# A change to a kernel

A Trainium2 kernel in raw Bass. Each change is traced through the code before it is run; then its result is given, and at the end why.

## The inputs

From the reference program:

~~~python
kernel_name = 'mk_gps_d2_gnn_r8_21a7ee'
~~~

The reference program's inputs, by name, type and shape:

~~~text
x: float32 [1250, 512]
src: int32 [20000]
dst: int32 [20000]
edge_attr_8: float32 [20000, 8]
L0_gnn_ln_g: float32 [512]
L0_gnn_ln_b: float32 [512]
L0_gnn_Wq: float32 [512, 512]
L0_gnn_bq: float32 [512]
L0_gnn_Wk: float32 [512, 512]
L0_gnn_bk: float32 [512]
L0_gnn_Wv: float32 [512, 512]
L0_gnn_bv: float32 [512]
L0_gnn_W1: float32 [512, 512]
L0_gnn_b1: float32 [512]
L0_gnn_W2: float32 [512, 512]
L0_gnn_b2: float32 [512]
L0_mix_Wqkv: float32 [1536, 512]
L0_mix_Wout: float32 [512, 512]
L0_mix_bout: float32 [512]
L0_ffn_Wg: float32 [512, 8]
L0_ffn_bg: float32 [8]
L0_ffn_W1: float32 [8, 512, 256]
L0_ffn_b1: float32 [8, 256]
L0_ffn_W2: float32 [8, 256, 512]
L0_ffn_b2: float32 [8, 512]
L1_gnn_W1l: float32 [512, 512]
L1_gnn_b1l: float32 [512]
L1_gnn_W1r: float32 [512, 512]
L1_gnn_W2l: float32 [512, 512]
L1_gnn_b2l: float32 [512]
L1_gnn_W2r: float32 [512, 512]
L1_gnn_ln1_w: float32 [512]
L1_gnn_ln1_b: float32 [512]
L1_gnn_ln2_w: float32 [512]
L1_gnn_ln2_b: float32 [512]
L1_mix_Wq: float32 [512, 512]
L1_mix_Wk: float32 [512, 512]
L1_mix_Wv: float32 [512, 512]
L1_mix_Wo: float32 [512, 512]
L1_mix_bo: float32 [512]
L1_mix_proj: float32 [266, 64]
L1_ffn_Wg: float32 [512, 16]
L1_ffn_bg: float32 [16]
L1_ffn_We: float32 [16, 512, 512]
L1_ffn_be: float32 [16, 512]
~~~

## The kernel

This version passes the check below. Parts that the changes do not touch are left out, as marked.

~~~python
from collections import namedtuple
from contextlib import ExitStack
import concourse.bass as bass
from concourse import mybir
import numpy as np
P = 128
N = 1250
D = 512
E = 20000
H = 8
HD = D // H
NT = 10
NP = NT * P
LAST = N - (NT - 1) * P
KC = D // P
GRP = [(0, 4), (4, 4), (8, 2)]
CH = [(0, 512), (512, 512), (1024, 256)]
EP = 125
# ... lines 19 to 25 left out
M = 266
MC = [(0, 128), (128, 128), (256, 10)]
# ... lines 28 to 62 left out
    return c, np.broadcast_to(np.arange(NP, dtype=np.float16), (P, NP)).copy()
class Build:
# ... lines 65 to 67 left out
    def over(self, name, new, shape, dt=F32, words=0):
        return self.nc.alloc_sbuf_tensor_at(f"s{self.stage}_{new}", shape, dt, offset=self.where[name] + 4 * words)
# ... lines 70 to 72 left out
        def sb(name, shape, dt=F32):
            self.where[name] = -(-nc.sbuf_base // 32) * 32
            return ctx.enter_context(nc.sbuf_tensor(f"s{n}_{name}", shape, dt))
# ... lines 76 to 84 left out
    def semaphore(self, name):
# ... lines 86 to 89 left out
    def link(ins):
        n[0] += 1
        ins.then_inc(sem, 1)
        eng.wait_ge(sem, n[0])
# ... lines 94 to 96 left out
        self.pe, self.banks, self.full, self.free, self.n = pe, banks, full, free, 0
    def take(self):
        n, k = self.n, len(self.banks)
        self.n += 1
        if n >= k:
            self.pe.wait_ge(self.free, n - k + 1)
        return self.banks[n % k]
    def done(self, ins):
        ins.then_inc(self.full, 1)
class Emptier:
    def __init__(self, eng, banks, full, free):
        self.eng, self.banks, self.full, self.free, self.n = eng, banks, full, free, 0
    def take(self):
        self.n += 1
        self.eng.wait_ge(self.full, self.n)
        return self.banks[(self.n - 1) % len(self.banks)]
    def done(self, ins):
        ins.then_inc(self.free, 1)
    def all_done(self):
        self.eng.wait_ge(self.free, self.n)
def product(nc, dst, lhs, rhs, first=True, last=True):
# ... lines 118 to 124 left out
def chunks(w, c0=0, cw=D):
    return [w[:, c, c0:c0 + cw] for c in range(w.shape[1])]
def transposes(nc, fill, rows, ident, t0, nt, c):
    dst = fill.take()
    for t in range(nt):
        last = nc.tensor.transpose(dst[:, t * P:(t + 1) * P], rows[:, t0 + t, c * P:(c + 1) * P], ident)
    fill.done(last)
class Norm:
# ... lines 133 to 135 left out
    def stats(self, link, rows, stats_sem):
# ... lines 137 to 153 left out
    def apply(self, out, rows, t):
        return self.nc.scalar.activation(out[:, t, :], rows[:, t, :], ACT.Identity, scale=self.ln[:, 1, t:t + 1],
                                         bias=self.ln[:, 2, t:t + 1])
class RowNorm:
# ... lines 158 to 160 left out
    def stats(self, dve, link, rows, n):
# ... lines 162 to 176 left out
        return self.nc.scalar.activation(out, rows, ACT.Identity, scale=self.ln[:, n % 4, 2:3], bias=self.ln[:, n % 4, 3:4])
# ... lines 178 to 181 left out
def prepare(b, top):
    nc, a = b.nc, b.a
    psb, _, _ = b.tools(top, "")
    b.cst = psb("cst", [P, 1056 + BITS])
# ... lines 186 to 188 left out
    b.cols = psb("cols", [P, 28])
# ... lines 190 to 198 left out
    cst = b.cst
    ident = cst[:, 0:128]
    b.sort = top.enter_context(ExitStack())
    psb, _, so = b.tools(b.sort, "scattered")
# ... lines 203 to 208 left out
    with ExitStack() as ctx:
        sb, ps, s = b.tools(ctx, "cst_in iota_in x_in ids_in ew_in gb_in zeroed stats roots root2 scaled xn tp tp_free onehot "
                                "chain_v counted offs_ps based pairs mm mm_free ids rec_ready pad_ready zero_in "
                                "pad_out kv_sb consts lnb")
# ... lines 213 to 228 left out
        bias = sb("bias", [P, 2, D])
# ... lines 230 to 233 left out
        before = sb("before", [EP, EP], BF16)
# ... lines 235 to 240 left out
        bank = [ps(f"bank{i}", [P, D]) for i in range(8)]
# ... lines 242 to 298 left out
        def _(act):
            n = [0]
            def take():
                n[0] += 1
                act.wait_ge(s.tp, n[0])
                return bank[(n[0] - 1) % 4]
# ... lines 305 to 319 left out
            for t in range(NT):
                nc.scalar.activation(xn[:, t, :], b.R0[:, t, :], ACT.Identity, scale=ln[:, 1, t:t + 1],
                                     bias=ln[:, 2, t:t + 1]).then_inc(s.xn, 1)
            act.wait_ge(s.gb_in, 16)
            for t0, nt in GRP:
                for c in range(KC):
                    src = take()
                    cols = slice(t0 * P, (t0 + nt) * P)
# ... lines 328 to 444 left out
            def take():
                n[0] += 1
                if n[0] > 4:
                    pe.wait_ge(s.tp_free, n[0] - 4)
                return bank[(n[0] - 1) % 4]
# ... lines 450 to 508 left out
def linear_attention(b, top):
    nc, a, cst = b.nc, b.a, b.cst
    ident = cst[:, 0:128]
    with ExitStack() as ctx:
        sb, ps, s = b.tools(ctx, "fa fa_free fd fd_free kmax kexp qsub qexp qn v_in krow qT_in ctx_in cv ca "
                                "dst_oh dst_ps dst_sb deg_out deg_in degmax q_in")
# ... lines 515 to 527 left out
        cx = sb("cx", [P, KC, P])
# ... lines 529 to 541 left out
        bank = [ps(f"bank{i}", [P, D]) for i in range(8)]
# ... lines 543 to 636 left out
        def _(act):
# ... lines 638 to 649 left out
            for m in range(KC):
                act.wait_ge(s.kmax, m + 1)
                nc.scalar.activation(kT[:, m, 0:N], kT[:, m, 0:N], ACT.Exp, bias=nmax[:, m:m + 1],
                                     accum_out=ksum[:, m:m + 1]).then_inc(s.kexp, 1)
# ... lines 654 to 736 left out
def edge_scores(b, top):
    nc, a = b.nc, b.a
    psb, _, _ = b.tools(top, "")
# ... lines 740 to 742 left out
    b.den = psb("den", [P, NT, 3 * H])
    b.fold = top.enter_context(ExitStack())
    psb, _, _ = b.tools(b.fold, "")
# ... lines 746 to 748 left out
    psb, _, _ = b.tools(b.mid, "")
# ... lines 750 to 754 left out
    with ExitStack() as ctx:
        sb, ps, s = b.tools(ctx, "loaded loaded1 qh ql identb zeroed ids idsT dist away ohT qe prod red wv_in vs vs_free v_sb")
# ... lines 757 to 774 left out
        recs, W, cst = b.recs, b.W, b.cst
# ... lines 776 to 903 left out
def edge_softmax(b, top):
    nc, cst = b.nc, b.cst
    G = ST // 16
    with ExitStack() as ctx:
        sb, ps, s = b.tools(ctx, "c srep_s tpw tps evac ends sel selc carried squared minus back spread tb fin less fw fw_free row1")
# ... lines 909 to 913 left out
        T = sb("T", [P, G, P])
        M = [sb(f"M{q}", [P, G, P]) for q in range(2)]
# ... lines 916 to 924 left out
        bank = [ps(f"sb{i}", [P, D]) for i in range(8)]
        W, recs = b.W, b.recs
        ident = cst[:, 0:128]
# ... lines 928 to 936 left out
        def _(dve):
# ... lines 938 to 984 left out
            def subtract(n):
# ... lines 986 to 1064 left out
def edge_sums(b, top):
    nc = b.nc
    with ExitStack() as ctx:
        sb, ps, s = b.tools(ctx, "zeroed made0 made1 oh0 oh1 used ready kept counts rounded stored split cv")
# ... lines 1069 to 1125 left out
        def _(pe):
            for t, g in groups_of(b, pe):
# ... lines 1128 to 1133 left out
                den = acc[:, bass.ds(g & 1, 1), 2, 256:256 + 3 * H].rearrange("p s w -> p (s w)") if t else acc[:, 0, 2, 256:256 + 3 * H]
# ... lines 1135 to 1178 left out
def attention_out(b, top):
    nc, a, cst = b.nc, b.a, b.cst
    ident = cst[:, 0:128]
    b.route = top.enter_context(ExitStack())
    psb, _, _ = b.tools(b.route, "")
# ... lines 1184 to 1189 left out
    with ExitStack() as ctx:
        sb, ps, s = b.tools(ctx, "fa fa_free fd fd_free fv fv_half fv_free lg lg_free pf pf_free b_in listed routed g_in normed biased stats sd scaled xf cv cp "
                                "consts expd shifted sums hot inv rows stored kept w12h w12l woh wol wo_used mixh mixl vTl")
# ... lines 1193 to 1198 left out
        sb("gap", [P, 112])
# ... lines 1200 to 1203 left out
        bias = b.over("wr_in", "bias", [P, 2, D])
        mixh, mixl = b.over("wr_in", "mixh", [P, KC, P], F32R, D), b.over("xnT", "mixl", [P, KC, NP], F32R)
        rden = b.over("wr_in", "rden", [P, NT, H], F32, 2 * D)
# ... lines 1207 to 1209 left out
        ix8, two, mp = sb("ix8", [P, 8], U32), b.over("wr_in", "two", [P, NT, 2, EXP0], F32, 2 * D + 160), sb("mp", [P, 2, EXP0])
# ... lines 1211 to 1215 left out
        ends = sb("ends", [P, 2])
# ... lines 1217 to 1229 left out
        bank = [ps(f"bank{i}", [P, D]) for i in range(8)]
        _, _, z = b.tools(ctx, "xt xts hid hb gel ht hts sec ysb wl_in")
# ... lines 1232 to 1234 left out
        over = lambda name, shape, words: b.over("xnT", name, shape, F32, words)
# ... lines 1236 to 1249 left out
        def _(sp):
# ... lines 1251 to 1255 left out
            sp.dma_start(bg[:, :], bcast(a["L0_ffn_bg"])).then_inc(s.g_in, 16)
# ... lines 1257 to 1260 left out
            for t in range(NT):
# ... lines 1262 to 1265 left out
                sp.wait_ge(s.xf, t + 1)
# ... lines 1267 to 1279 left out
        def _(pool):
# ... lines 1281 to 1284 left out
            def mixed(t):
# ... lines 1286 to 1290 left out
                nc.gpsimd.tensor_tensor(mixl[:, :, t * P:(t + 1) * P], x, mixh[:, :, :], ALU.subtract).then_inc(s.mixl, 1)
            def biased(t):
                nc.gpsimd.tensor_tensor(R0[:, t, :], R0[:, t, :], bias[:, 0, :], ALU.add).then_inc(s.biased, 1)
# ... lines 1294 to 1307 left out
        def _(dve):
# ... lines 1309 to 1311 left out
            def weigh(t):
                v.tensor_tensor(vals[:, t, :].rearrange("p (h d) -> p h d", h=H), vals[:, t, :].rearrange("p (h d) -> p h d", h=H),
                                rden[:, t, :].unsqueeze(2).broadcast_to([P, H, HD]), ALU.mult).then_inc(s.normed, 1)
# ... lines 1315 to 1320 left out
            for c in range(KC):
                dve.wait_ge(s.w12h, c + 1)
                v.tensor_tensor(w12l[:, c, :], b.w12[:, c, :], w12h[:, c, :], ALU.subtract).then_inc(s.w12l, 1)
# ... lines 1324 to 1338 left out
            for c in range(KC):
                dve.wait_ge(s.woh, c + 1)
                v.tensor_tensor(wol[:, c, :], wo[:, c, :], woh[:, c, :], ALU.subtract).then_inc(s.wol, 1)
# ... lines 1342 to 1347 left out
            def choose(t):
                dve.wait_ge(s.lg, t + 1)
                if t == 0:
                    dve.wait_ge(s.g_in, 32)
# ... lines 1352 to 1358 left out
                if t == NT - 1:
                    link(v.tensor_tensor(late[:, :], two[:, t, 0, :], two[:, t, 1, :], ALU.add))
                    v.tensor_scalar(both[:, t, :], late[:, :], ends[:, 0:1], None, ALU.mult).then_inc(s.sums, 1)
                else:
                    v.tensor_tensor(both[:, t, :], two[:, t, 0, :], two[:, t, 1, :], ALU.add).then_inc(s.sums, 1)
# ... lines 1364 to 1447 left out
            v.tensor_tensor(lgs[:, :, :], lgs[:, :, :], top8[:, :, 0:1].broadcast_to([P, NT, EXP0]), ALU.subtract).then_inc(s.shifted, 1)
# ... lines 1449 to 1479 left out
        def _(act):
# ... lines 1481 to 1494 left out
            for t in range(NT + 1):
                if t:
                    norm.apply(act, vals[:, t - 1, :], R0[:, t - 1, :], t - 1).then_inc(s.xf, 1)
# ... lines 1498 to 1504 left out
            nc.scalar.activation(lgs[:, :, :], lgs[:, :, :], ACT.Exp).then_inc(s.expd, 1)
            nc.scalar.activation(b.best[:, :, :], b.best[:, :, :], ACT.Exp).then_inc(s.expd, 1)
# ... lines 1507 to 1532 left out
        def _(pe):
# ... lines 1534 to 1546 left out
            def counts(t):
                pe.wait_ge(s.sums, t + 1)
# ... lines 1549 to 1553 left out
            for t in range(2):
                pe.wait_ge(s.normed, t + 1)
# ... lines 1556 to 1558 left out
            pe.wait_ge(s.g_in, 32)
            for t in range(NT + 2):
# ... lines 1561 to 1566 left out
                if t < NT:
                    dst = fd.take()
                    pe.wait_ge(s.mixl, t + 1)
                    xh, xl = chunks(mixh, 0, P), tile(mixl, t)
                    product(nc, dst[:, :], xh + xl + xh, chunks(woh) * 2 + chunks(wol), last=False).then_inc(s.wo_used, 1)
                    pe.wait_ge(s.fv_free, t + 1)
                    xh, xl = chunks(vTh[t % 2], 0, P), chunks(vTl[t % 2], 0, P)
                    fd.done(product(nc, dst[:, :], xh + xl + xh, chunks(w12h) * 2 + chunks(w12l), first=False))
                if t + 2 < NT:
                    pe.wait_ge(s.normed, t + 3)
                    turn(fv, t + 2)
                if 1 <= t <= NT:
                    pe.wait_ge(s.xf, t)
# ... lines 1580 to 1645 left out
def sage(b, top):
    nc, a, cst = b.nc, b.a, b.cst
    ident = cst[:, 0:128]
    with ExitStack() as ctx:
        sb, ps, s = b.tools(ctx, "fa fa_free fy fy_half fy_free fd fd_free stats sd scaled xn z_in hn hw hb h1 cv  "
                                "mid at_in w_in b_in lnv_in x3a wv_in wk_in whi wll wrl xf xlo x_out xh xl wvh wvl wkh wkl fv fv_free b2_in c24 cbt cbs b_hi b_st bb bbs acc")
# ... lines 1652 to 1656 left out
        xhi = [sb(f"xhi{i}", [P, KC, P], F32R) for i in range(2)]
        xlo = [b.over("xnT", f"xlo{i}", [P, KC, P], F32R, (8 + i) * D) for i in range(2)]
# ... lines 1659 to 1666 left out
        bank = [ps(f"bank{i}", [P, D]) for i in range(8)]
        R0, xn, xnT, AT = b.R0, b.vals, b.xnT, b.AT
        GB = 4
        g_in = [b.semaphore(f"g_in{i}") for i in range(GB)]
# ... lines 1671 to 1677 left out
        T = [P, KC, NP]
        xh, xl = b.xh, b.xl = b.over("h", "xh", T, F32R), b.over("xnT", "xl", T, F32R)
        wv, wvl = b.over("w_reg", "wv", [P, KC, D]), b.over("w_reg", "wvl", [P, KC, D], F32R)
        wvh = sb("wvh", [P, KC, D], F32R)
        xf = b.over("wvh", "xf", [P, KC, P])
# ... lines 1683 to 1694 left out
        def _(sp):
# ... lines 1696 to 1719 left out
            sp.wait_ge(s.xlo, NT)
            for i, (c0, cw) in enumerate(CH):
                sp.dma_start(xnT[:, :, c0:c0 + cw], xT_dram[:, :, c0:c0 + cw]).then_inc(xT_in[i], 16)
# ... lines 1723 to 1725 left out
        def _(pe):
# ... lines 1727 to 1757 left out
            def parts(fill, t, high, low):
                pe.wait_ge(s.fa_free, NT + t + 1)
                pe.wait_ge(s.xlo, t + 1)
# ... lines 1761 to 1793 left out
            for t in range(NT):
                pe.wait_ge(s.xl, min(t // 4, len(CH) - 1) + 1)
# ... lines 1796 to 1798 left out
        def _(act):
# ... lines 1800 to 1804 left out
            def h_in(t):
                src = fa.take()
                if t:
                    act.wait_ge(s.xlo, t)
                nc.scalar.activation(xf[:, :, :], src[:, :].rearrange("p (c n) -> p c n", c=KC), ACT.Copy).then_inc(s.xf, 1)
# ... lines 1810 to 1829 left out
            for layer, rows in ((0, h), (1, xn)):
                if layer:
# ... lines 1832 to 1836 left out
                    act.wait_ge(s.xlo, NT)
                for t in range(NT + 1):
# ... lines 1839 to 1853 left out
                    if layer and 4 <= t < 4 + len(CH):
                        act.wait_ge(xT_in[t - 4], 16)
                        c0, cw = CH[t - 4]
                        nc.scalar.activation(xh[:, :, c0:c0 + cw], xnT[:, :, c0:c0 + cw], ACT.Copy).then_inc(s.xh, 1)
# ... lines 1858 to 1867 left out
        def _(dve):
# ... lines 1869 to 1874 left out
            v.tensor_tensor(comb3[:, :, EXP0:2 * EXP0], b.comb[:, :, :], comb3[:, :, 0:EXP0], ALU.subtract).then_inc(s.c24, 1)
# ... lines 1876 to 1882 left out
            def h_low(t):
# ... lines 1884 to 1886 left out
                v.tensor_tensor(xlo[t % 2][:, :, :], xf[:, :, :], xhi[t % 2][:, :, :], ALU.subtract).then_inc(s.xlo, 1)
# ... lines 1888 to 1896 left out
            def expert_sums(t):
                for k in range(2):
                    n = 2 * t + k
                    dve.wait_ge(g_in[n % GB], 16 * (n // GB + 1))
# ... lines 1901 to 1915 left out
            for layer, out in ((0, h), (1, xn)):
# ... lines 1917 to 1922 left out
                for t in range(NT + 3):
# ... lines 1924 to 1931 left out
                    if layer and 5 <= t < 5 + len(CH):
                        c0, cw = CH[t - 5]
                        dve.wait_ge(s.xh, t - 4)
                        v.tensor_tensor(xl[:, :, c0:c0 + cw], xnT[:, :, c0:c0 + cw], xh[:, :, c0:c0 + cw], ALU.subtract).then_inc(s.xl, 1)
                    if layer and t in (3, 4):
                        for c in range(2 * t - 6, 2 * t - 4):
                            dve.wait_ge(s.wvh, c + 1)
                            v.tensor_tensor(wvl[:, c, :], wv[:, c, :], wvh[:, c, :], ALU.subtract).then_inc(s.wvl, 1)
# ... lines 1940 to 1948 left out
            for c in range(KC):
                dve.wait_ge(s.wkh, c + 1)
                v.tensor_tensor(wkl[:, c, :], wk[:, c, :], wkh[:, c, :], ALU.subtract).then_inc(s.wkl, 1)
        @block.gpsimd
        def _(pool):
            for n in range(2 * NT):
                if n >= GB:
                    pool.wait_ge(s.acc, n - GB + 1)
                nc.gpsimd.indirect_dma_start(out=yg[n % GB], out_offset=None, in_=b.y_slots,
                                             in_offset=bass.IndirectOffsetOnAxis(ap=b.pos[:, n // 2, n % 2:n % 2 + 1], axis=0)
                                             ).then_inc(g_in[n % GB], 16)
            def w_low(c):
                pool.wait_ge(s.whi, c + 1)
                if c < KC:
                    nc.gpsimd.tensor_tensor(wll[:, c, :], wl[:, c, :], wlh[:, c, :], ALU.subtract).then_inc(s.wll, 1)
                else:
                    nc.gpsimd.tensor_tensor(wrl[c - KC], wr[c - KC], wrh[:, c - KC, :], ALU.subtract).then_inc(s.wrl, 1)
# ... lines 1966 to 1985 left out
def performer(b, top):
    nc, a, cst = b.nc, b.a, b.cst
    ident = cst[:, 0:128]
    EPS = 1e-4
    NORM = float(HD) ** -0.25
    VW = HD + 1
    with ExitStack() as ctx:
        sb, ps, s = b.tools(ctx, "w_in whs wls p_in p_zero ones_in bo biased cv "
# ... lines 1994 to 2000 stand in the diff
        sb("E0", [P, H * M])
        sb("sq_reg", [P, 4 * M])
        pj = sb("pj", [P, 2, M])
        sb("gap", [P, 8 * D - (H + 6) * M - 4])
        sb("xh_reg", [P, KC * NP])
        sb("v_reg", [P, NT * H * VW])
        xh, xl, v32 = b.xh, b.xl, b.v32
        assert b.where["xh_reg"] == b.where_xh and b.where["v_reg"] == b.where_v32
        qp = [b.over("vals", f"qp{i}", [P, 3, D], F32, i * 3 * D) for i in range(2)]
        cx = b.over("v_reg", "cx", [P, 36, HD])
        heads_of = lambda x, cw, i: x[:cw, 12 * i:12 * i + 12, :].rearrange("p (q b) d -> p q b d", b=3)[:, :, 0:3:2, :]
        placed = lambda x, cw, i, h: x[:cw, 12 * i + 3 * (h // 2) + h % 2:12 * i + 3 * (h // 2) + h % 2 + 2, :].rearrange("p b d -> p (b d)")
        sb("E1", [P, H * M])
        cT, ks = sb("cT", [P, H, M]), sb("ks", [P, H, M])
        assert b.where["E1"] == b.where_wkl and b.where["cT"] == b.where_wkh
        WH = [b.wkh, b.over("E0", "WqH", [P, KC, D], F32R), b.over("E1", "WoH", [P, KC, D], F32R)]
        WL = [b.wkl, b.over("E1", "WqL", [P, KC, D], F32R), b.over("cT", "WoL", [P, KC, D], F32R)]
        sq = [b.over("sq_reg", f"sq{i}", [P, D], F32, i * D) for i in range(2)]
        eq = [b.over("E0", "ef0", [P, 4, M]), b.over("E0", "ef1", [P, 4, M], F32, 4 * M), b.over("sq_reg", "ef2", [P, 4, M])]
        diag = sb("diag", [P, 2, NT, H])
        kmax, kb, qmax, qb, den, rd = (sb(n, [P, NT, H]) for n in ("kmax", "kb", "qmax", "qb", "den", "rd"))
        g1 = sb("g1", [P, 4])
# ... lines 2023 to 2028 stand in the diff
        sums, mean = sb("sums", [P, KC, NT]), sb("mean", [P, KC])
        sc, mx8, ix8 = sb("sc", [1, 3, EXP1]), sb("mx8", [1, 8]), sb("ix8", [1, 8], U32)
        total, gate = sb("total", [1, 2]), sb("gate", [P, 1])
        norm = RowNorm(nc, sb, "n", s.stats, s.sd, s.normed)
        xf, xfT = b.over("AT", "xf", [P, NT, D]), b.over("AT", "xfT", T, F32, KC * NP)
        fh, fl = b.over("AT", "fh", T, F32R), b.over("xnT", "fl", T, F32R)
        wes, weh, wel = b.over("AT", "wes", [P, KC, D], F32, 2 * KC * NP), b.over("E0", "weh", [P, KC, D], F32R), b.over("ks", "wel", [P, KC, D], F32R)
        y = b.over("vals", "y", [P, NT, D])
# ... lines 2037 to 2043 stand in the diff
            W = ("L1_mix_Wq", "L1_mix_Wo")
            sp.wait_ge(s.p_zero, 1)
            for i in range(2):
                sp.dma_start(pj[i * HD:(i + 1) * HD, i, :], a["L1_mix_projT"]).then_inc(s.p_in, 16)
            for i in range(2):
                if i:
                    sp.wait_ge(s.wls, i)
                sp.dma_start(wst[:, :, :], row_chunks(a[W[i]])).then_inc(s.w_in, 16)
                if i == 0:
                    sp.dma_start(bo[:, :], bcast(a["L1_mix_bo"])).then_inc(s.bo, 16)
                    sp.dma_start(wg[:, :, :], row_chunks(a["L1_ffn_Wg"])).then_inc(s.g_in, 16)
                    sp.dma_start(bg[:, :], bcast(a["L1_ffn_bg"], 1)).then_inc(s.g_in, 16)
            sp.wait_ge(s.wls, 2)
            sp.wait_ge(s.idx, 1)
# ... lines 2058 to 2061 left out
            sp.dma_start(be[:, :], a["L1_ffn_be"][bass.ds(e, 1), :].broadcast_to([P, D])).then_inc(s.be_in, 16)
            for t in range(NT):
                sp.wait_ge(s.y, t + 1)
                sp.dma_start(b.out[t * P:t * P + valid(t), :], y[:valid(t), t, :]).then_inc(s.out_s, 16)
            sp.wait_ge(s.out_s, 16 * NT)
        @block.gpsimd
        def _(pool):
            g = nc.gpsimd
            g.memset(pj[:, :, :], 0.0).then_inc(s.p_zero, 1)
            def split(i):
                pool.wait_ge(s.w_in, 16 * (i + 1))
                g.tensor_copy(WH[i + 1][:, :, :], wst[:, :, :]).then_inc(s.whs, 1)
                pool.wait_ge(s.whs, i + 1)
                g.tensor_tensor(WL[i + 1][:, :, :], wst[:, :, :], WH[i + 1][:, :, :], ALU.subtract).then_inc(s.wls, 1)
            pool.wait_ge(s.bo, 16)
            for t in range(NT):
# ... lines 2078 to 2088 stand in the diff
        def dash_pair(nc, dsts, t, h):
            c, cols = h // 2, slice(t * P, (t + 1) * P)
            for i, dst in enumerate(dsts):
                half = slice(i * HD, (i + 1) * HD)
                last = nc.tensor.matmul(dst[:, 0:M], kf[half, c, cols], pj[half, i, :], start=True, stop=True)
            return last
        @block.tensor
        def _(pe):
            fs = Filler(pe, bank[0:4], s.fs, s.fs_free)
            dg = Filler(pe, bank[7:8], s.sq_used, s.dg_free)
            def transposed(i, x, nsq):
# ... lines 2100 to 2102 left out
                def squares(k):
                    m, (c0, cw) = k // len(CH), CH[k % len(CH)]
                    pe.wait_ge(s.sqs, nsq + k + 1)
                    for t in range(cw // P):
                        last = nc.tensor.matmul(dst2[:, (c0 // P + t) * H + 2 * m:(c0 // P + t) * H + 2 * m + 2],
                                                sq[k % 2][:, t * P:(t + 1) * P], cst[:, 648:650], start=True, stop=True)
                    last.then_inc(s.sq_used, 1)
                    return last
                for k in range(KC * len(CH)):
                    m, (c0, cw) = k // len(CH), CH[k % len(CH)]
                    dst = fs.take()
                    fs.done(product3(nc, dst[:, 0:cw], chunks(WH[i], m * P, P), chunks(WL[i], m * P, P),
                                     chunks(xh, c0, cw), chunks(xl, c0, cw)))
                    if k:
                        squares(k - 1)
                squares(KC * len(CH) - 1)
            transposed(0, None, 0)
            pe.wait_ge(s.p_in, 32)
            pe.wait_ge(s.fs_free, fs.n)
            km = Filler(pe, bank[0:6], s.km, s.km_free)
            for t in range(NT):
                for h in range(0, H, 2):
                    dsts = [km.take(), km.take()]
                    dash_pair(nc, dsts, t, h).then_inc(s.km, 2)
            pe.wait_ge(s.ones_in, 1)
            gx = Filler(pe, bank[7:8], s.gx, s.gx_free)
            pe.wait_ge(s.dg_free, 1)
            pe.wait_ge(s.gm, 1)
            dst = gx.take()
            gx.done(nc.tensor.transpose(dst[0:1, 0:P], g1[:, 0:1], ident))
            pe.wait_ge(s.gm, 2)
            dst = gx.take()
            gx.done(nc.tensor.matmul(dst[:, 0:1], ones[0:1, :], gr[:, 0:1], start=True, stop=True))
# ... lines 2136 to 2138 left out
            for r in range(2):
                for t in range(NT + 2):
                    if t < NT:
                        for h in range(0, 4, 2):
                            dsts = [ek.take(), ek.take()]
                            dash_pair(nc, dsts, t, 4 * r + h).then_inc(s.ek, 2)
                    if r and t == 2:
                        pe.wait_ge(s.ctx_in, 4)
                    if t >= 2:
                        u, n = t - 2, r * NT + t - 2
                        pe.wait_ge(s.ekb, n + 1)
                        for h in range(4):
                            last = nc.tensor.matmul(bank[4 + h][:VW, 0:M], v32[:valid(u), u, 4 * r + h, :], eq[n % 3][:valid(u), h, :],
                                                    start=(u == 0), stop=(u == NT - 1), skip_group_check=True)
                        last.then_inc(s.used, 1)
# ... lines 2154 to 2164 stand in the diff
                kbf.done(nc.tensor.matmul(dst[:, 0:M], ones[HD:VW, :], cT[HD:VW, h, :], start=True, stop=True))
            pe.wait_ge(s.ct_free, 3)
            dg.n = 0
            transposed(1, None, KC * len(CH))
            pe.wait_ge(s.qin, 1)
            pe.wait_ge(s.fs_free, fs.n)
            pe.wait_ge(s.kb_in, H)
            pe.wait_ge(s.dg_free, 2)
# ... lines 2173 to 2208 stand in the diff
            tr = Filler(pe, bank[4:6], s.tr, s.tr_free)
            for t in range(NT + 2):
                if t < NT:
                    dst = fo.take()
                    fo.done(product3(nc, dst[:, :], tile(xh, t), tile(xl, t), chunks(WH[2]), chunks(WL[2])))
                if t >= 2:
                    pe.wait_ge(s.xf, t - 1)
                    dst = tr.take()
                    for c in range(KC):
                        last = nc.tensor.transpose(dst[:, c * P:(c + 1) * P], xf[:, t - 2, c * P:(c + 1) * P], ident)
                    tr.done(last)
            pe.wait_ge(s.g_in, 32)
            pe.wait_ge(s.mean, 1)
            product(nc, bank[6][0:1, 0:EXP1], [mean[:, c:c + 1] for c in range(KC)], chunks(wg, 0, EXP1)).then_inc(s.lgp, 1)
            pe.wait_ge(s.gate, 1)
            nc.tensor.matmul(bank[7][:, 0:1], ones[0:1, :], total[:, 1:2], start=True, stop=True).then_inc(s.gp, 1)
            pe.wait_ge(s.fo_free, NT)
            fe = Filler(pe, bank[0:4], s.fe, s.fe_free)
            for t in range(NT):
                dst = fe.take()
                cols = slice(t * P, (t + 1) * P)
                pe.wait_ge(s.xlo, t + 1)
                for c in range(KC):
                    if t == 0:
                        pe.wait_ge(s.wel, c + 1)
                    for n, (x, w) in enumerate(((fh, weh), (fl, weh), (fh, wel))):
                        last = nc.tensor.matmul(dst[:, :], x[:, c, cols], w[:, c, :], start=(c == 0 and n == 0), stop=(c == KC - 1 and n == 2))
                fe.done(last)
        @block.scalar
        def _(act):
            f = nc.scalar.activation
            fs = Emptier(act, bank[0:4], s.fs, s.fs_free)
            def transposed(nsq):
                for k in range(KC * len(CH)):
                    m, (c0, cw) = k // len(CH), CH[k % len(CH)]
# ... lines 2244 to 2246 left out
                    f(sq[k % 2][:, 0:cw], src[:, 0:cw], ACT.Square, scale=NORM).then_inc(s.sqs, 1)
                    fs.done(f(kf[:, m, c0:c0 + cw], src[:, 0:cw], ACT.Copy, scale=NORM))
# ... lines 2249 to 2251 left out
            for r in range(2):
                for t in range(NT):
                    n = r * NT + t
                    if n >= 3:
                        act.wait_ge(s.used, n - 2)
                    for h in range(4):
                        src = ek.take()
                        ek.done(f(eq[n % 3][:valid(t), h, :], src[:valid(t), 0:M], ACT.Exp, bias=kb[:valid(t), t, 4 * r + h:4 * r + h + 1]))
                act.wait_ge(s.used, (r + 1) * NT)
# ... lines 2261 to 2269 stand in the diff
                kbe.done(f(ks[:, h, :], src[:, 0:M], ACT.Copy))
# ... lines 2271 to 2297 stand in the diff
                    norm.root(act, t)
                if 1 <= t <= NT:
                    norm.apply(act, xf[:, t - 1, :], R0[:, t - 1, :], t - 1).then_inc(s.xf, 1)
                if t >= 3:
                    u = t - 3
                    src = tr.take()
                    for c in range(KC):
                        last = f(xfT[:, c, u * P:u * P + valid(u)], src[:, c * P:c * P + valid(u)], ACT.Copy, accum_out=sums[:, c, u:u + 1])
                    if valid(u) < P:
                        last = f(xfT[:, :, N:NP], src[:, :].rearrange("p (c n) -> p c n", c=KC)[:, :, valid(u):P], ACT.Copy)
                    tr.done(last)
            tr.all_done()
            act.sem_inc(s.sums, 1)
            for t in range(NT):
                f(fh[:, :, t * P:(t + 1) * P], xfT[:, :, t * P:(t + 1) * P], ACT.Copy).then_inc(s.xhi, 1)
            act.wait_ge(s.sc, 1)
            f(sc[:, 2, :], sc[:, 1, :], ACT.Exp).then_inc(s.ex, 1)
            for c in range(KC):
                act.wait_ge(we_in[c], 16)
                f(weh[:, c, :], wes[:, c, :], ACT.Copy).then_inc(s.weh, 1)
        @block.vector
        def _(dve):
            v = nc.vector
            link = chain(dve, s.cv)
            v.memset(ones[:, :], 1.0)
            link(v.memset(kmax[:, :, :], -BIG))
# ... lines 2324 to 2329 stand in the diff
                                ALU.mult).then_inc(s.dg_free, 1)
                dve.wait_ge(s.dg_free, i)
            half_norms(1)
            km = Emptier(dve, bank[0:6], s.km, s.km_free)
            for t in range(NT):
                for h in range(H):
                    src = km.take()
                    km.done(v.tensor_reduce(kmax[:valid(t), t, h:h + 1], src[:valid(t), 0:M], AX.X, ALU.max))
# ... lines 2338 to 2344 left out
            src = gx.take()
            gx.done(v.tensor_copy(g1[:, 1:2], src[:, 0:1]))
            gx.all_done()
            v.tensor_scalar(kb[:, :, :], diag[:, 0, :, :], -1.0, g1[:, 1:2], ALU.mult, ALU.subtract).then_inc(s.kbias, 1)
            for n in range(2 * NT):
                w = valid(n % NT)
                dve.wait_ge(s.ek_free, 4 * n + 4)
                v.tensor_scalar_add(eq[n % 3][:w, :, :], eq[n % 3][:w, :, :], EPS).then_inc(s.ekb, 1)
            dve.wait_ge(s.used, 2 * NT)
            link(v.tensor_scalar(cx[:, 1:36:3, :], ones[:, 0:HD].unsqueeze(1).broadcast_to([P, 12, HD]), 0.0, None, ALU.mult))
            dve.sem_inc(s.qin, 1)
# ... lines 2356 to 2388 stand in the diff
                src = fo.take()
                fo.done(v.tensor_tensor(R0[:, t, :], R0[:, t, :], src[:, :], ALU.add))
                fo.all_done()
                norm.stats(dve, link, R0[:, t, :], t)
                if t:
                    norm.scales(dve, link, t - 1)
            norm.scales(dve, link, NT - 1)
            dve.wait_ge(s.sums, 1)
            link(v.tensor_reduce(mean[:, :], sums[:, :, :], AX.X, ALU.add))
            v.tensor_scalar(mean[:, :], mean[:, :], 1.0 / N, None, ALU.mult).then_inc(s.mean, 1)
            dve.wait_ge(s.lgp, 1)
            link(v.tensor_tensor(sc[:, 0, :], bank[6][0:1, 0:EXP1], bg[:, :], ALU.add))
            link(v.max(mx8[:, :], sc[:, 0, :]))
            v.max_index(ix8[:, :], mx8[:, :], sc[:, 0, :]).then_inc(s.idx, 1)
            v.tensor_scalar(sc[:, 1, :], sc[:, 0, :], mx8[:, 0:1], None, ALU.subtract).then_inc(s.sc, 1)
            for t in range(NT):
                dve.wait_ge(s.xhi, t + 1)
                cols = slice(t * P, (t + 1) * P)
                v.tensor_tensor(fl[:, :, cols], xfT[:, :, cols], fh[:, :, cols], ALU.subtract).then_inc(s.xlo, 1)
            dve.wait_ge(s.ex, 1)
            link(v.tensor_reduce(total[:, 0:1], sc[:, 2, :], AX.X, ALU.add))
            v.reciprocal(total[:, 1:2], total[:, 0:1]).then_inc(s.gate, 1)
            dve.wait_ge(s.gp, 1)
            link(v.tensor_copy(gate[:, :], bank[7][:, 0:1]))
            for c in range(KC):
                dve.wait_ge(s.weh, c + 1)
                v.tensor_tensor(wel[:, c, :], wes[:, c, :], weh[:, c, :], ALU.subtract).then_inc(s.wel, 1)
            dve.wait_ge(s.be_in, 16)
            fe = Emptier(dve, bank[0:4], s.fe, s.fe_free)
# ... lines 2418 to 2455 left out
~~~

## The check

Each version is built for the chip and then run in the instruction-level simulator with its race detector on. The run must end, and the outputs must be finite and agree with the reference within bounds. A version can fail by a data race, a semaphore race, a deadlock, NaN or inf, wrong values, a read of memory that it has not written, or a refusal by the build. The simulator fills memory that was never written with NaN and refuses most reads of bytes that still belong to an earlier tile.

## Change 1, to the kernel above

~~~diff
--- before.py
+++ after.py
@@ -1994,7 +1994,7 @@
                                 "fs fs_free fk fk_free sqs sq_used dg_free qin "
                                 "km km_free gm gx gx_free kbias ek ek_free ekb ctx_in ct ct_free kb_ps kb_in "
                                 "dq dq_free kmx qbias rden scaled tq tq_free used oq_half oq_free fo fo_free o_in scr "
-                                "g_in stats sd normed xf tr tr_free sums mean lgp idx sc ex gate gp xhi xlo weh wel be_in fe fe_free y out_s")
+                                "g_in stats sd normed xf tr tr_free sums mean lgp idx sc ex gate gp xhi xlo weh wel be_in fe fe_free y out_s masked ends")
         T = [P, KC, NP]
         kf = b.over("AT", "kf", T, F32)
         wst = b.over("AT", "wst", [P, KC, D], F32, 2 * KC * NP)
@@ -2023,6 +2023,8 @@
         gr = sb("gr", [1, 4])
         ones = sb("ones", [P, P])
         scratch = sb("scratch", [P, M])
+        ends = b.over("gap", "ends", [20, H // 2, 2, HD])
+        mask = sb("mask", [20, 2])
         bo = b.over("AT", "bo", [P, D], F32, 2 * KC * NP + KC * D)
         we_in = [b.semaphore(f"we_in{c}") for c in range(KC)]
         wg, bg, be = sb("wg", [P, KC, EXP1]), sb("bg", [1, EXP1]), sb("be", [P, D])
@@ -2037,7 +2039,7 @@
         bank = [ps(f"bank{i}", [P, D]) for i in range(8)]
         R0 = b.R0
         valid = lambda t: P if t < NT - 1 else LAST
-        GH = [(t0, nt, h) for t0, nt in GRP for h in range(H)]
+        PAIRS = [(t0, q) for t0 in range(0, NT, 2) for q in range(H // 2)]
         block = ctx.enter_context(nc.Block())
         @block.sync
         def _(sp):
@@ -2078,11 +2080,11 @@
                 g.tensor_tensor(R0[:, t, :], R0[:, t, :], bo[:, :], ALU.add).then_inc(s.biased, 1)
             pool.wait_ge(s.used, 2 * NT)
             split(0)
-            for k, (t0, nt, h) in enumerate(GH):
-                for t in range(nt):
-                    if t == 0:
-                        pool.wait_ge(s.rden, k + 1)
-                    g.tensor_scalar(eq[k % 3][:, t, :], eq[k % 3][:, t, :], EPS, rd[:, t0 + t, h:h + 1], ALU.add,
+            for k, (t0, q) in enumerate(PAIRS):
+                pool.wait_ge(s.rden, k + 1)
+                for n in range(4):
+                    h = 2 * q + n % 2
+                    g.tensor_scalar(eq[k % 3][:, n, :], eq[k % 3][:, n, :], EPS, rd[:, t0 + n // 2, h:h + 1], ALU.add,
                                     ALU.mult).then_inc(s.scaled, 1)
                 if k == 2:
                     split(1)
@@ -2154,11 +2156,15 @@
             pe.wait_ge(s.ctx_in, 8)
             pe.wait_ge(s.ek_free, ek.n)
             ct = Filler(pe, bank[0:3], s.ct, s.ct_free)
-            for c0, cw in MC:
+            for c0, cw in MC[:2]:
                 dst = ct.take()
                 for h in range(H):
                     last = nc.tensor.transpose(dst[:cw, h * HD:(h + 1) * HD], cT[:HD, h, c0:c0 + cw], ident[:HD, :HD])
                 ct.done(last)
+            dst = ct.take()
+            for q in range(H // 2):
+                last = nc.tensor.transpose(dst[:20, q * HD:(q + 1) * HD], cT[:HD, 2 * q:2 * q + 2, MC[2][0]:M], ident[:HD, :HD])
+            ct.done(last)
             kbf = Filler(pe, bank[4:7], s.kb_ps, s.kb_in)
             for h in range(H):
                 dst = kbf.take()
@@ -2173,36 +2179,36 @@
             dq = Filler(pe, bank[0:3], s.dq, s.dq_free)
             tq = Filler(pe, bank[3:6], s.tq, s.tq_free)
             oq = Filler(pe, bank[6:8], s.used, s.oq_free)
-            nq = 0
-            def dashes(k, tiles):
-                if k < len(GH):
-                    t0, nt, h = GH[k]
-                    for t in tiles[:max(0, nt - tiles[0])]:
-                        dst = dq.take()
-                        c, cols = h // 2, slice((t0 + t) * P, (t0 + t + 1) * P)
-                        dq.done(nc.tensor.matmul(dst[:, 0:M], kf[:, c, cols], pj[:, h % 2, :], start=True, stop=True))
-            for k in range(len(GH) + 3):
-                dashes(k, (0, 1, 2))
+            def dashes(k, t):
+                if k < len(PAIRS):
+                    t0, q = PAIRS[k]
+                    dsts = [dq.take(), dq.take()]
+                    dash_pair(nc, dsts, t0 + t, 2 * q).then_inc(s.dq, 2)
+            for k in range(len(PAIRS) + 3):
+                dashes(k, 0)
                 if k >= 3:
-                    t0, nt, h = GH[k - 3]
+                    t0, q = PAIRS[k - 3]
                     pe.wait_ge(s.tq_free, 3 * (k - 2))
-                    if h % 2 == 0:
-                        pair = oq.take()
+                    dst = oq.take()
                     xs = qp[(k - 3) % 2]
-                    for i, (_, cw) in enumerate(MC):
-                        last = nc.tensor.matmul(pair[:, 0:nt * P], placed(cx, cw, i, h), xs[:cw, i, 0:nt * P], start=(h % 2 == 0 and i == 0),
-                                                stop=(h % 2 == 1 and i == 2))
-                    last.then_inc(s.used, 1)
-                dashes(k, (3,))
-                if 2 <= k < len(GH) + 2:
-                    t0, nt, h = GH[k - 2]
-                    nq += nt
-                    pe.wait_ge(s.scaled, nq)
-                    for c0, cw in MC:
+                    for n in range(4):
+                        i, h = n // 2, n % 2
+                        nc.tensor.matmul(dst[:, 0:2 * P], placed(cx, P, i, 2 * q + h), xs[:, i, 2 * h * P:2 * (h + 1) * P], start=(n == 0), stop=False)
+                    oq.done(nc.tensor.matmul(dst[:, 0:2 * P], ends[:, q, :, :].rearrange("p b d -> p (b d)"), xs[:20, 2, 0:2 * P], start=False, stop=True))
+                dashes(k, 1)
+                if 2 <= k < len(PAIRS) + 2:
+                    e = eq[(k - 2) % 3]
+                    pe.wait_ge(s.scaled, 4 * (k - 1))
+                    for c0, cw in MC[:2]:
                         dst = tq.take()
-                        for t in range(nt):
-                            last = nc.tensor.transpose(dst[:cw, t * P:(t + 1) * P], eq[(k - 2) % 3][:, t, c0:c0 + cw], ident)
+                        for n in range(4):
+                            t, h = n // 2, n % 2
+                            last = nc.tensor.transpose(dst[:, (2 * h + t) * P:(2 * h + t + 1) * P], e[:, n, c0:c0 + cw], ident)
                         tq.done(last)
+                    dst = tq.take()
+                    for t in range(2):
+                        last = nc.tensor.transpose(dst[:20, t * P:(t + 1) * P], e[:, 2 * t:2 * t + 2, MC[2][0]:M], ident)
+                    tq.done(last)
             pe.wait_ge(s.oq_free, oq.n)
             pe.wait_ge(s.wls, 2)
             fo = Filler(pe, bank[0:4], s.fo, s.fo_free)
@@ -2261,9 +2267,13 @@
                 for h in range(4):
                     f(cT[:VW, 4 * r + h, :], bank[4 + h][:VW, 0:M], ACT.Copy).then_inc(s.ctx_in, 1)
             ct = Emptier(act, bank[0:3], s.ct, s.ct_free)
-            for i, (_, cw) in enumerate(MC):
+            for i, (_, cw) in enumerate(MC[:2]):
                 src = ct.take()
                 ct.done(f(heads_of(cx, cw, i), src[:cw, :].rearrange("p (q b d) -> p q b d", q=4, b=2), ACT.Copy))
+            src = ct.take()[:20, 0:4 * HD].rearrange("p (q d) -> p q d", d=HD)
+            act.wait_ge(s.masked, 1)
+            f(ends[:, :, 0, :], src, ACT.Copy, scale=mask[:, 0:1]).then_inc(s.ends, 1)
+            ct.done(f(ends[:, :, 1, :], src, ACT.Copy, scale=mask[:, 1:2]))
             kbe = Emptier(act, bank[4:7], s.kb_ps, s.kb_in)
             for h in range(H):
                 src = kbe.take()
@@ -2271,27 +2281,25 @@
             transposed(KC * len(CH))
             dq = Emptier(act, bank[0:3], s.dq, s.dq_free)
             tq = Emptier(act, bank[3:6], s.tq, s.tq_free)
-            for k in range(len(GH) + 3):
-                if k < len(GH):
-                    t0, nt, h = GH[k]
+            for k in range(len(PAIRS) + 3):
+                if k < len(PAIRS):
+                    t0, q = PAIRS[k]
                     if k >= 3:
                         act.wait_ge(s.tq, 3 * (k - 2))
-                    for t in range(nt):
+                    for n in range(4):
                         act.wait_ge(s.qbias, dq.n + 1)
                         src = dq.take()
-                        dq.done(f(eq[k % 3][:, t, :], src[:, 0:M], ACT.Exp, bias=qb[:, t0 + t, h:h + 1]))
+                        dq.done(f(eq[k % 3][:, n, :], src[:, 0:M], ACT.Exp, bias=qb[:, t0 + n // 2, 2 * q + n % 2:2 * q + n % 2 + 1]))
                 if k >= 3:
-                    t0, nt, h = GH[k - 3]
-                    if h % 2:
-                        act.wait_ge(s.used, 2 * NT + k - 2)
-                        f(xh[:, h // 2, t0 * P:(t0 + nt) * P], bank[6 + ((k - 3) // 2) % 2][:, 0:nt * P], ACT.Copy).then_inc(s.oq_half, 1)
-                if 2 <= k < len(GH) + 2:
-                    t0, nt, h = GH[k - 2]
+                    t0, q = PAIRS[k - 3]
+                    act.wait_ge(s.used, 2 * NT + k - 2)
+                    f(xh[:, q, t0 * P:(t0 + 2) * P], bank[6 + (k - 3) % 2][:, 0:2 * P], ACT.Copy).then_inc(s.oq_half, 1)
+                if 2 <= k < len(PAIRS) + 2:
                     if k >= 4:
                         act.wait_ge(s.used, 2 * NT + k - 3)
-                    for i, (_, cw) in enumerate(MC):
+                    for i, (cw, w) in enumerate(((P, 4 * P), (P, 4 * P), (20, 2 * P))):
                         src = tq.take()
-                        tq.done(f(qp[(k - 2) % 2][:cw, i, 0:nt * P], src[:cw, 0:nt * P], ACT.Copy))
+                        tq.done(f(qp[k % 2][:cw, i, 0:w], src[:cw, 0:w], ACT.Copy))
             tr = Emptier(act, bank[4:6], s.tr, s.tr_free)
             for t in range(NT + 3):
                 if t < NT:
@@ -2324,6 +2332,8 @@
             one = ones[:, 0:NT * H].rearrange("p (t h w) -> p t h w", t=NT, h=H)
             link(v.tensor_copy(v32[:, :, :, HD:VW], one))
             dve.sem_inc(s.ones_in, 1)
+            v.tensor_scalar(mask[:, 0:1], cst[:20, 603:604], 10.0, None, ALU.is_lt)
+            v.tensor_scalar(mask[:, 1:2], cst[:20, 603:604], 10.0, None, ALU.is_ge).then_inc(s.masked, 1)
             def half_norms(i):
                 dve.wait_ge(s.sq_used, i * KC * len(CH))
                 v.tensor_scalar(diag[:, i - 1, :, :], bank[7][:, 0:NT * H].rearrange("p (t h) -> p t h", t=NT), 0.5, None,
@@ -2356,33 +2366,33 @@
             half_norms(2)
             dve.wait_ge(s.kb_in, H)
             oq = Emptier(dve, bank[6:8], s.oq_half, s.oq_free)
-            n, before = 0, 0
-            for k in range(len(GH) + 3):
-                if 1 <= k <= len(GH):
-                    t0, nt, h = GH[k - 1]
-                    before += nt
-                    dve.wait_ge(s.dq_free, before)
-                    for t in range(nt):
-                        if before - nt + t:
-                            dve.wait_ge(s.scr, before - nt + t)
-                        v.scalar_tensor_tensor(out=scratch[:, :], in0=eq[(k - 1) % 3][:, t, :], scalar=EPS, in1=ks[:, h, :],
-                                               op0=ALU.add, op1=ALU.mult, accum_out=den[:, t0 + t, h:h + 1]).then_inc(s.scr, 1)
-                    dve.wait_ge(s.scr, before)
-                    v.reciprocal(rd[:, t0:t0 + nt, h:h + 1], den[:, t0:t0 + nt, h:h + 1]).then_inc(s.rden, 1)
-                if k < len(GH):
-                    t0, nt, h = GH[k]
-                    for t in range(t0, t0 + nt):
+            n = 0
+            for k in range(len(PAIRS) + 3):
+                if 1 <= k <= len(PAIRS):
+                    t0, q = PAIRS[k - 1]
+                    dve.wait_ge(s.dq_free, 4 * k)
+                    for m in range(4):
+                        t, h = t0 + m // 2, 2 * q + m % 2
+                        if 4 * k - 4 + m:
+                            dve.wait_ge(s.scr, 4 * k - 4 + m)
+                        v.scalar_tensor_tensor(out=scratch[:, :], in0=eq[(k - 1) % 3][:, m, :], scalar=EPS, in1=ks[:, h, :],
+                                               op0=ALU.add, op1=ALU.mult, accum_out=den[:, t, h:h + 1]).then_inc(s.scr, 1)
+                    dve.wait_ge(s.scr, 4 * k)
+                    v.reciprocal(rd[:, t0:t0 + 2, 2 * q:2 * q + 2], den[:, t0:t0 + 2, 2 * q:2 * q + 2]).then_inc(s.rden, 1)
+                if k < len(PAIRS):
+                    t0, q = PAIRS[k]
+                    for m in range(4):
+                        t, h = t0 + m // 2, 2 * q + m % 2
                         n += 1
                         dve.wait_ge(s.dq, n)
                         v.tensor_reduce(qmax[:, t, h:h + 1], bank[(n - 1) % 3][:, 0:M], AX.X, ALU.max, negate=True).then_inc(s.kmx, 1)
                         dve.wait_ge(s.kmx, n)
                         v.tensor_tensor(qb[:, t, h:h + 1], qmax[:, t, h:h + 1], diag[:, 1, t, h:h + 1], ALU.subtract).then_inc(s.qbias, 1)
                 if k >= 3:
-                    t0, nt, h = GH[k - 3]
-                    if h % 2:
-                        src = oq.take()
-                        cols = slice(t0 * P, (t0 + nt) * P)
-                        oq.done(v.tensor_tensor(xl[:, h // 2, cols], src[:, 0:nt * P], xh[:, h // 2, cols], ALU.subtract))
+                    t0, q = PAIRS[k - 3]
+                    src = oq.take()
+                    cols = slice(t0 * P, (t0 + 2) * P)
+                    oq.done(v.tensor_tensor(xl[:, q, cols], src[:, 0:2 * P], xh[:, q, cols], ALU.subtract))
             fo = Emptier(dve, bank[0:4], s.fo, s.fo_free)
             for t in range(NT):
                 dve.wait_ge(s.biased, t + 1)
~~~

### Trace

1. The hunks in order:
 - Semaphores `masked` and `ends` are added.
 - `ends` is laid over `gap`, shape [20, 4, 2, 64]. `mask` is a new [20, 2] tensor.
 - `GH` becomes `PAIRS`: 5 tile pairs × 4 head pairs = 20 trips.
 - Pool scales four `eq` slots per trip, signalling `scaled`.
 - PE's ct phase uses two full transposes plus one of the 10-column tails of head pairs.
 - PE's main loop takes `dash_pair` on banks 0-2, five products on banks 6-7, and transposes on banks 3-5.
 - ACT fills `ends`, then runs its loop.
 - DVE builds `mask`, then runs its loop over den, rd, qmax, qb and xl.

2. Does the dq ring count correctly? Each trip takes four banks from three and raises `s.dq` by 2 twice. Trip 0 takes indices 0-3, and index 3 needs `dq_free` >= 1. ACT's first exp gives that after `qbias` >= 1, which DVE raises after reading bank 0 on `s.dq` >= 1; PE has already given 2. In trip 7 the indices are 28-31. Index 29 needs `dq_free` 27, reached in ACT trip 6. Index 30 needs 28, the end of that trip. Index 31 needs 29, the first exp of trip 7. The last trip ends at 80 on both sides. DVE's `bank[(n - 1) % 3]` is the same ring, and ACT frees a bank only after `qbias`, so the DVE read is covered.

3. Is there a cycle among the four engines? In PE trip k, `tq_free >= 3*(k-2)` is produced by ACT trip k-1, whose own `used` waits need products from PE trip k-1. ACT trip k needs `tq >= 3*(k-2)`, produced by PE trip k-1. PE's `scaled >= 4*(k-1)` needs Pool's item k-2, which needs `rden` k-1 from DVE trip k-1. `oq.take()` number k-3 needs `oq_free` k-4, reached in DVE trip k-2. At k=3, 10 and 22 each wait points backward, so no cycle appears. Pool's `split(1)` waits for a DMA released by `wls` 1, from `split(0)`.

4. Do slots match? `n = 2t+h` in `dash_pair` (t outer, h inner), in the ACT bias, in DVE's m and in Pool's scale. `eq[k%3]` is rewritten at k after the transposes of k-3. `qp[k%2]` at k is item k-2, and PE reads `qp[(k-3)%2]` for item k-3, the same parity rule. Rewriting waits `used >= 2NT+k-3`, the product of item k-4. This closes.

5. Are the product operands right? Transposes put tile t of head h at column block 2h+t, and PE reads `2*h*P:2*(h+1)*P`. `placed(cx, P, i, 2q+h)` yields blocks 3q+h and 3q+h+1, whose middle block is zero, so head 0 fills output rows 0-63 and head 1 rows 64-127. The tail transpose of `e[:, 2t:2t+2, 256:266]` gives 20 rows ordered (head, feature), and `cT[:HD, 2q:2q+2, 256:266]` gives the same order. `start=(n == 0)` clears the bits of the whole bank, per the Trainium skill's PSUM page, and covers all 256 columns; the others accumulate. `dash_pair` sends its two row tiles to different banks. The two ranges are legal.

6. Is `mask` ready? DVE writes both columns, with `masked` on the second, and ACT waits for it. The first column completes earlier on the strict FIFO engine queue. The contents of `cst` column 603 are set in left-out lines; taken as a row index, `< 10` and `>= 10` select the two heads. `s.ends` has no printed waiter; PE's `ct_free >= 3` follows both `ends` writes.

7. How large is `gap`, over which `ends` lies? `sb("gap", [P, 8 * D - (H + 6) * M - 4])` is 4096 - 14·266 - 4 = 4096 - 3728 = 368 words, 1472 bytes. `ends` takes 4·2·64 = 512 words, 2048 bytes. It therefore exceeds the gap by 144 words. What comes next is `sb("xh_reg", [P, KC * NP])`. In the layout, E0 has 2128 words, sq_reg 1064, pj 532 padded to 536 and gap 368, total 4096. All boundaries are multiples of 32 bytes, so `xh_reg` starts exactly at word 368 of gap. `over` allocates at a bare offset, so no printed check bounds it.

8. Which bytes collide? Words 368-511 of `ends` are `xh[0:20, 0, 0:144]`. They are the last 16 words of q=2, b=1 and all of q=3. `b.xh` lives there, as the assert on `where_xh` says.

9. Is `xh` still live when `ends` is written? ACT fills `ends` before `transposed(KC * len(CH))`. PE then executes `pe.wait_ge(s.ct_free, 3)` and `transposed(1, None, ...)`, whose products read `chunks(xh, c0, cw)` for the query projection. So the queries of tokens 0-143 are computed with 20 of the 512 high input parts replaced by context sums or masked zeros, the matching `xl` unchanged. The order is fully fixed by `ct_free`, so this is not a race. The earlier readers in `transposed(0)` have been drained by ACT's own `fs`.

10. Does the reverse overwrite occur too? At k=3 ACT writes `xh[:, 0, 0:256]` with the first attention output. PE reads `ends[:, 3]` first at k=6, and the tail of `ends[:, 2]` at k=5. PE at k=5 waits `tq_free` 9, after ACT trip 4, hence after that write: ordered. So the tail context of pair 3, and part of head 5, becomes attention output for every later tile group and for the first one. All values are finite.

11. Other overlays: WoH over E1 is 2048 of 2128 words, and Wo's low part over `cT` is written by Pool after `rden` 3, after cT's transposes and kbf reads. `mask` adds 8 bytes, padded. Nothing further fails.

12. Forecast: synchronisation and head arithmetic hold, but the overlay damages live query inputs and the tail context of heads 5-7 on every schedule. The data are finite and ordered, so no race and no NaN is expected. The remaining doubt is whether the damage, limited to ten features of some heads and 144 tokens' queries, stays within the bounds.

Verdict before the run: it gives wrong values (chance of passing: 10 in 100).

### Result

The version was refused by the build.

~~~text
AssertionError: matmul: the stationary operand (lhsT) lowers to [[2128, 64], [266, 2], [1, 10]], which must be a [K, M] pattern with exactly one free dimension (got 3 dims including the partition dim); slice or rearrange lhsT so its free dims merge (the compiler back end: "RHS AP can only have one free dimension")
  line 2463, in kernel: build_program(nc, a, out)
  line 2453, in build_program: stage(b, top)
  line 2097, in performer: @block.tensor
  line 2166, in _: last = nc.tensor.transpose(dst[:20, q * HD:(q + 1) * HD], cT[:HD, 2 * q:2 * q + 2, MC[2][0]:M], ident[:HD, :HD])
~~~

## Trying a fix

The message names `cT[:HD, 2 * q:2 * q + 2, MC[2][0]:M]`: 64 partitions, then two heads 266 words apart with ten columns each. `transpose` makes it the stationary operand, which may have only one free dimension. Joining two tails in one transpose set this off. The same slip stands in `e[:, 2 * t:2 * t + 2, MC[2][0]:M]`. A repair that keeps the two tails in one transpose must supply 20 evenly spaced columns. Taking the odd head's first ten features as its tail does it without another copy: columns 256 to 275 of the joined pair are contiguous, and the odd head's chunks start at 10 and 138. Both `cT` and `e` need this order. Steps 7 to 9 also hold: `ends` overruns `gap` into live `xh`, so it moves to `vals`, past `qp`'s 3072 words.

~~~diff
--- before.py
+++ after.py
@@ -2024,5 +2024,5 @@
         ones = sb("ones", [P, P])
         scratch = sb("scratch", [P, M])
-        ends = b.over("gap", "ends", [20, H // 2, 2, HD])
+        ends = b.over("vals", "ends", [20, H // 2, 2, HD], F32, 6 * D)
         mask = sb("mask", [20, 2])
         bo = b.over("AT", "bo", [P, D], F32, 2 * KC * NP + KC * D)
@@ -2160,9 +2160,11 @@
                 dst = ct.take()
                 for h in range(H):
-                    last = nc.tensor.transpose(dst[:cw, h * HD:(h + 1) * HD], cT[:HD, h, c0:c0 + cw], ident[:HD, :HD])
+                    f0 = c0 + MC[2][1] * (h % 2)
+                    last = nc.tensor.transpose(dst[:cw, h * HD:(h + 1) * HD], cT[:HD, h, f0:f0 + cw], ident[:HD, :HD])
                 ct.done(last)
             dst = ct.take()
             for q in range(H // 2):
-                last = nc.tensor.transpose(dst[:20, q * HD:(q + 1) * HD], cT[:HD, 2 * q:2 * q + 2, MC[2][0]:M], ident[:HD, :HD])
+                tails = cT[:HD, 2 * q:2 * q + 2, :].rearrange("p h m -> p (h m)")[:, MC[2][0]:MC[2][0] + 20]
+                last = nc.tensor.transpose(dst[:20, q * HD:(q + 1) * HD], tails, ident[:HD, :HD])
             ct.done(last)
             kbf = Filler(pe, bank[4:7], s.kb_ps, s.kb_in)
@@ -2204,9 +2206,11 @@
                         for n in range(4):
                             t, h = n // 2, n % 2
-                            last = nc.tensor.transpose(dst[:, (2 * h + t) * P:(2 * h + t + 1) * P], e[:, n, c0:c0 + cw], ident)
+                            f0 = c0 + MC[2][1] * h
+                            last = nc.tensor.transpose(dst[:, (2 * h + t) * P:(2 * h + t + 1) * P], e[:, n, f0:f0 + cw], ident)
                         tq.done(last)
                     dst = tq.take()
                     for t in range(2):
-                        last = nc.tensor.transpose(dst[:20, t * P:(t + 1) * P], e[:, 2 * t:2 * t + 2, MC[2][0]:M], ident)
+                        tails = e[:, 2 * t:2 * t + 2, :].rearrange("p n m -> p (n m)")[:, MC[2][0]:MC[2][0] + 20]
+                        last = nc.tensor.transpose(dst[:20, t * P:(t + 1) * P], tails, ident)
                     tq.done(last)
             pe.wait_ge(s.oq_free, oq.n)
~~~

Each stationary operand now has one free dimension, and each head's 266 features are covered once, in the same order on both sides. `ends` takes words 3072 to 3583 of `vals`, past both `qp` tiles and inside `y`'s 5120 words, and `y` is written after the last product. The remaining risks are column 603 of `cst`, whose left-out contents the masks need as a row index, and a `Copy` with a per-partition scale. Passing is likely. Chance of passing: 77 in 100.

The patched version passed the check.

The pass confirms that both tail transposes build and that the new feature order and the new place of `ends` give values within bounds (the patched version was not run on a chip). The patch cures the fault and gives up no part of the change. The move of `ends` was never tested alone. The forecast's order of `y`'s writes, like the contents of column 603, rests on left-out lines.

## Why change 1 failed

The message allows the stationary operand exactly one free dimension. Two dimensions that both hold more than one element merge only when the outer step equals the inner step times the inner count, and 266 is not 1·10. Before the change `cT[:HD, h, c0:c0 + cw]` gave one head, so one run. Which ten features form a head's tail is free, since the products sum over all 266. An overlay by bare offset must also fit the dead space under it.

On a chip. The build refuses this version, so no program exists and nothing reaches a chip.

The trace in hindsight. Step 5 went wrong. It saw that the tail transpose "gives 20 rows ordered (head, feature)", checking only the order of the elements, and took two separated runs as fit for the stationary side of a transpose. The printed shape of `cT`, [P, H, M], already gave the steps and counts. The change's other two-block stationary operands, `placed(...)` and `ends[:, q, :, :].rearrange(...)`, merge because they are contiguous. Step 11's "Nothing further fails" and step 12's forecast of a mismatch are wrong through the same oversight: the build refuses the kernel before any value exists.

Steps 7 to 10 recount correctly, but the build stopped before that overlay could act, so no run shows it alone. The patched version places `ends` in `vals` and lacks it.

To carry over. When a change joins slices into one matmul or transpose, write the stationary operand's step and count pairs and check that the free dimensions merge into one, besides checking the order of the elements.
